# A change to a kernel

A Trainium2 kernel in Tile for eight cores. Each change is traced through the code before it is run; then its result is given, and at the end why.

## The inputs

From the reference program:

~~~python
kernel_name = 'mk_macaron_d1_jaxref_r8_71a774'
~~~

The reference program's inputs, by name, type and shape, before any split over the cores:

~~~text
L0_attn_x: bfloat16 [2, 2048, 256]
L0_attn_conv_w: bfloat16 [3, 256, 192]
L0_attn_conv_b: bfloat16 [192]
L0_attn_wq: bfloat16 [64, 8, 64]
L0_attn_bq: bfloat16 [8, 64]
L0_attn_wk: bfloat16 [64, 8, 64]
L0_attn_bk: bfloat16 [8, 64]
L0_attn_wv: bfloat16 [64, 8, 64]
L0_attn_bv: bfloat16 [8, 64]
L0_attn_wo: bfloat16 [8, 64, 64]
L0_attn_bo: bfloat16 [64]
L0_attn_proj_w: bfloat16 [64, 256]
L0_attn_proj_b: bfloat16 [256]
L0_ffn_gate_up_proj: bfloat16 [8, 352, 256]
L0_ffn_down_proj: bfloat16 [8, 256, 176]
L0_ffn_router_w: bfloat16 [8, 256]
~~~

## The kernel

This version passes the check below. Lines that stand in the diff are not repeated here, as marked.

~~~python
import numpy as np
import concourse.bass as bass
import concourse.tile as tile
from concourse import mybir
BF = mybir.dt.bfloat16
FH = mybir.dt.float16
F32 = mybir.dt.float32
ACTF = mybir.ActivationFunctionType
ALU = mybir.AluOpType
AX = mybir.AxisListType
GROUPS = [list(range(8))]
def input_shard_spec():
    return {"L0_attn_x": ("core_a", ("core_b", "hbm"), None)}
def kernel(tc, ins, outs):
    nc = tc.nc
    V, S, G, T, DS = nc.vector, nc.scalar, nc.gpsimd, nc.tensor, nc.sync
    ins = {k: v[tuple(slice(None) for _ in v.shape)] for k, v in ins.items()}
    x = ins["L0_attn_x"]
    out = outs[0][:, :, :]
    with tc.sbuf_pool(name="const", bufs=1) as cp, \
            tc.sbuf_pool(name="work", bufs=2) as wp, \
# ... lines 22 to 52 stand in the diff
        pbn = cp.tile([1, 256], BF, name="pbn")
        with nc.allow_non_contiguous_dma(reason="small bias columns"):
            DS.dma_start(out=bqv[:, 0, :], in_=ins["L0_attn_bq"].rearrange("h k -> (h k)").rearrange("(c p) -> p c", p=128))
            DS.dma_start(out=bqv[:, 1, :], in_=ins["L0_attn_bv"].rearrange("h k -> (h k)").rearrange("(c p) -> p c", p=128))
            cbs = ins["L0_attn_conv_b"]
            DS.dma_start(out=cb[0:64, 0:1], in_=cbs[64:128].unsqueeze(1))
            DS.dma_start(out=cb[64:128, 0:1], in_=cbs[64:128].unsqueeze(1))
            DS.dma_start(out=cb[0:64, 1:2], in_=cbs[0:64].unsqueeze(1))
            DS.dma_start(out=cb[64:128, 1:2], in_=cbs[128:192].unsqueeze(1))
            DS.dma_start(out=bo[:], in_=ins["L0_attn_bo"].unsqueeze(1))
            DS.dma_start(out=pbn[:], in_=ins["L0_attn_proj_b"].unsqueeze(0))
        pid = DS.partition_id()
        selt = np.zeros((8, 8), np.float32)
        for r in range(8):
            if r % 4:
                selt[r, r - 1] = 1.0
# ... lines 69 to 157 stand in the diff
                V.max(out=m8[:, t, :], in_=lg[:, t, :])
            df = wp.tile([128, n], F32, tag="df" + tag, name="df")
            V.tensor_tensor(out=df[:], in0=m8[:, :, 0], in1=m8[:, :, 1], op=ALU.subtract)
            th = wp.tile([128, n], F32, tag="th" + tag, name="th")
            S.activation(out=th[:], in_=df[:], func=ACTF.Tanh, scale=0.5)
            hi = wp.tile([128, n], F32, tag="hi" + tag, name="hi")
            V.tensor_scalar(out=hi[:], in0=th[:], scalar1=0.5, scalar2=None, op0=ALU.mult)
            lo = wp.tile([128, n], F32, tag="lo" + tag, name="lo")
            V.tensor_scalar(out=lo[:], in0=th[:], scalar1=-0.25, scalar2=0.25, op0=ALU.mult, op1=ALU.add)
            bc = lambda a: a.unsqueeze(2).broadcast_to([128, n, 8])
            g1 = wp.tile([128, n, 8], F32, tag="g1" + tag, name="g1")
            V.tensor_tensor(out=g1[:], in0=lg[:], in1=bc(m8[:, :, 0]), op=ALU.is_ge)
            g2 = wp.tile([128, n, 8], F32, tag="g2" + tag, name="g2")
            V.tensor_tensor(out=g2[:], in0=lg[:], in1=bc(m8[:, :, 1]), op=ALU.is_ge)
            V.tensor_tensor(out=g1[:], in0=g1[:], in1=bc(hi[:]), op=ALU.mult)
            V.tensor_tensor(out=g1[:], in0=g1[:], in1=bc(lo[:]), op=ALU.add)
            cwt = wp.tile([128, n, 8], FH, tag="cwt" + tag, name="cwt")
            V.tensor_tensor(out=cwt[:], in0=g1[:], in1=g2[:], op=ALU.mult)
            pt = ps([8, n, 128], FH, "t", 2)
            for t in range(n):
                T.transpose(pt[:, t, :], cwt[:, t, :], idh[:])
            cT = wp.tile([8, n * 128], FH, tag="cT" + tag, name="cT")
            V.tensor_copy(out=cT[:], in_=pt[:].rearrange("e t p -> e (t p)"))
            px = ps([128, n * 128], F32, "t", 2)
            T.matmul(px[:], lhsT=selT[:].rearrange("e a b -> e (a b)"), rhs=cT[:], start=True, stop=True)
# ... lines 183 to 415 stand in the diff
~~~

## The check

Each version is built for the chip and then run in the instruction-level simulator with its race detector on. The run must end, and the outputs must be finite and agree with the reference within bounds. A version can fail by a data race, a semaphore race, a deadlock, NaN or inf, wrong values, a read of memory that it has not written, or a refusal by the build. The simulator fills memory that was never written with NaN and refuses most reads of bytes that still belong to an earlier tile. Tile gives a tile its slot at its first write; tiles of one tag take their slots in the order in which the code first writes them, while other ready work may be reordered; a deadlock over slots is found when the kernel is built.

## Change 1, to the kernel above

~~~diff
--- before.py
+++ after.py
@@ -22,31 +22,55 @@
             tc.psum_pool(name="ps", bufs=1) as pp:
         def ps(shape, dt, tag, bufs):
             return pp.tile(shape, dt, tag=tag, bufs=bufs, name="ps_" + tag)
-        xs = cp.tile([128, 4, 256], BF, name="xs")
-        DS.dma_start(out=xs[:], in_=x.rearrange("a (t p) d -> p (a t) d", p=128))
+        wz = cp.tile([128, 512], BF, name="wz")
+        V.memset(wz[:], 0.0)
+        def ident(dt, name):
+            t = cp.tile([128, 128], dt, name=name)
+            G.memset(t[:], 0.0)
+            G.affine_select(out=t[:], in_=t[:], compare_op=ALU.not_equal, fill=1.0, base=0,
+                            pattern=[[-1, 128]], channel_multiplier=1)
+            return t
+        idb = ident(BF, "idb")
+        idh = ident(FH, "idh")
+        mh = cp.tile([128, 2], F32, name="mh")
+        V.memset(mh[:], -0.5)
+        xv = x.rearrange("a (t p) d -> p (a t) d", p=128)
+        xs = [None] * 4
+        xh = []
+        for half in (1, 0):
+            t = cp.tile([128, 2, 256], BF, name="xs%d" % half)
+            (DS if half else S).dma_start(out=t[:], in_=xv[:, half * 2:half * 2 + 2, :])
+            xs[half * 2], xs[half * 2 + 1] = t[:, 0, :], t[:, 1, :]
+        gsrc = ins["L0_ffn_gate_up_proj"].rearrange("e r d -> (e r d)").rearrange("(s p f) -> p s f", s=2, p=128)
+        wn = []
+        JC = [(0, 3), (3, 6), (6, 9), (9, 11)]
+        def load_wn(c):
+            a, b = JC[c]
+            t = cp.tile([128, 2, (b - a) * 256], BF, name="wn%d" % c)
+            (DS, S)[c % 2].dma_start(out=t[:], in_=gsrc[:, :, a * 256:b * 256])
+            wn.append(t)
+        load_wn(0)
         rwn = cp.tile([8, 256], BF, name="rwn")
         S.dma_start(out=rwn[:], in_=ins["L0_ffn_router_w"])
-        wn = cp.tile([128, 2, 11 * 256], BF, name="wn")
-        gsrc = ins["L0_ffn_gate_up_proj"].rearrange("e r d -> (e r d)").rearrange("(s p f) -> p s f", s=2, p=128)
-        for s in range(2):
-            for c in range(2):
-                lo, hi = (0, 6 * 256) if c == 0 else (6 * 256, 11 * 256)
-                (DS if s == 0 else S).dma_start(out=wn[:, s, lo:hi], in_=gsrc[:, s, lo:hi])
-        dn = cp.tile([128, 2, 8, 176], BF, name="dn")
+        load_wn(1)
+        wqkv = cp.tile([64, 3, 512], BF, name="wqkv")
+        won = cp.tile([128, 4, 64], BF, name="won")
+        pw = cp.tile([64, 256], BF, name="pw")
+        for i, n in enumerate(("wq", "wk", "wv")):
+            DS.dma_start(out=wqkv[:, i, :], in_=ins["L0_attn_" + n].rearrange("d h k -> d (h k)"))
+        load_wn(2)
+        load_wn(3)
+        S.dma_start(out=won[:], in_=ins["L0_attn_wo"].rearrange("h k o -> (h k) o").rearrange("(c p) o -> p c o", p=128))
+        S.dma_start(out=pw[:], in_=ins["L0_attn_proj_w"])
+        dn = []
         for dt in range(2):
-            DS.dma_start(out=dn[:, dt, :, :],
-                         in_=ins["L0_ffn_down_proj"][:, dt * 128:(dt + 1) * 128, :].rearrange("e p h -> p e h"))
+            t = cp.tile([128, 8, 176], BF, name="dn%d" % dt)
+            DS.dma_start(out=t[:], in_=ins["L0_ffn_down_proj"][:, dt * 128:(dt + 1) * 128, :].rearrange("e p h -> p e h"))
+            dn.append(t[:].rearrange("p e h -> p (e h)"))
         cw = cp.tile([128, 3, 2, 192], BF, name="cw")
         for t in range(3):
             DS.dma_start(out=cw[:, t, :, :],
                          in_=ins["L0_attn_conv_w"][t, :, :].rearrange("(k p) c -> p k c", p=128))
-        wqkv = cp.tile([64, 3, 512], BF, name="wqkv")
-        for i, n in enumerate(("wq", "wk", "wv")):
-            DS.dma_start(out=wqkv[:, i, :], in_=ins["L0_attn_" + n].rearrange("d h k -> d (h k)"))
-        won = cp.tile([128, 4, 64], BF, name="won")
-        DS.dma_start(out=won[:], in_=ins["L0_attn_wo"].rearrange("h k o -> (h k) o").rearrange("(c p) o -> p c o", p=128))
-        pw = cp.tile([64, 256], BF, name="pw")
-        DS.dma_start(out=pw[:], in_=ins["L0_attn_proj_w"])
         bqv = cp.tile([128, 2, 4], BF, name="bqv")
         cb = cp.tile([128, 2], BF, name="cb")
         bo = cp.tile([64, 1], BF, name="bo")
@@ -69,89 +93,68 @@
         seld = nc.inline_tensor(selt, name="halo_sel")
         hsel = cp.tile([128, 8], F32, name="hsel")
         DS.dma_start(out=hsel[:], in_=seld[bass.ds(pid, 1), :].partition_broadcast(128))
-        def ident(dt, name):
-            t = cp.tile([128, 128], dt, name=name)
-            G.memset(t[:], 0.0)
-            G.affine_select(out=t[:], in_=t[:], compare_op=ALU.not_equal, fill=1.0, base=0,
-                            pattern=[[-1, 128]], channel_multiplier=1)
-            return t
-        idb = ident(BF, "idb")
-        idh = ident(FH, "idh")
-        mh = cp.tile([128, 4], F32, name="mh")
-        V.memset(mh[:], -0.5)
+        pwm = ps([128, 512], F32, "t", 2)
+        for i in range(6):
+            T.matmul(pwm[:], lhsT=wz[:, 0:128], rhs=wz[:], start=True, stop=True)
+        def ln_stats(src, tag):
+            n = len(src)
+            st = wp.tile([128, n, 6], F32, tag="st" + tag, name="st", bufs=3)
+            mv = wp.tile([128, n, 2], F32, tag="mv" + tag, name="mv", bufs=3)
+            for t in range(n):
+                V.bn_stats(out=st[:, t, :], in_=src[t])
+                V.bn_aggr(out=mv[:, t, :], in_=st[:, t, :])
+            ve = wp.tile([128, n], F32, tag="ve" + tag, name="ve", bufs=3)
+            V.tensor_scalar(out=ve[:], in0=mv[:, :, 1], scalar1=1e-5, scalar2=None, op0=ALU.add)
+            rs = wp.tile([128, n], F32, tag="rs" + tag, name="rs", bufs=3)
+            G.tensor_tensor(out=rs[:], in0=ve[:], in1=mh[:, 0:n], op=ALU.pow)
+            return mv, rs
+        def norm(src, mv, rs, t, tag):
+            h = wp.tile([128, 256], FH, tag="h" + tag, name="h", bufs=3)
+            V.tensor_scalar(out=h[:], in0=src, scalar1=mv[:, t, 0:1], scalar2=rs[:, t:t + 1],
+                            op0=ALU.subtract, op1=ALU.mult)
+            return h
+        def transpose_h(h):
+            pt = ps([128, 2, 128], FH, "t", 2)
+            for k in range(2):
+                T.transpose(pt[:, k, :], h[:, k * 128:(k + 1) * 128], idh[:])
+            return pt
+        h1T = [cp.tile([128, 2, 256], FH, name="h1T%d" % i) for i in range(2)]
+        xT = cp.tile([128, 2, 512], BF, name="xT")
+        lnx = [None, None]
+        for half in (1, 0):
+            lnx[half] = ln_stats([xs[half * 2], xs[half * 2 + 1]], "a%d" % half)
+            for c in range(2):
+                pt = transpose_h(norm(xs[half * 2 + c], lnx[half][0], lnx[half][1], c, "a"))
+                S.copy(out=h1T[half][:, :, c * 128:(c + 1) * 128], in_=pt[:])
         selT = cp.tile([8, 8, 16], FH, name="selT")
         G.memset(selT[:], 0.0)
         G.affine_select(out=selT[:], in_=selT[:], compare_op=ALU.not_equal, fill=1.0, base=0,
                         pattern=[[-1, 8], [0, 16]], channel_multiplier=1)
-        mq = cp.tile([128, 128], BF, name="mq")
-        G.memset(mq[:], 0.0)
-        G.affine_select(out=mq[:], in_=mq[:], compare_op=ALU.is_ge, fill=-1e9, base=0,
-                        pattern=[[-1, 128]], channel_multiplier=1)
-        ms = cp.tile([128, 128], BF, name="ms")
-        G.memset(ms[:], 0.0)
-        G.affine_select(out=ms[:], in_=ms[:], compare_op=ALU.is_ge, fill=-1e9, base=0,
-                        pattern=[[1, 128]], channel_multiplier=-1)
-        onez = cp.tile([128, 2, 128], BF, name="onez")
-        G.memset(onez[:], 0.0)
-        G.memset(onez[:, 0, 0:64], 1.0)
-        G.memset(onez[:, 1, 64:128], 1.0)
         onesb = cp.tile([128, 128], BF, name="onesb")
         V.memset(onesb[:], 1.0)
-        kbd = cp.tile([128, 4, 2, 128], FH, name="kbd")
-        G.memset(kbd[:], 0.0)
-        vz = cp.tile([128, 4, 2, 128], FH, name="vz")
-        G.memset(vz[:], 0.0)
-        wqT = cp.tile([128, 4, 128], BF, name="wqT")
-        G.memset(wqT[:], 0.0)
-        wkT = cp.tile([128, 4, 2, 64], BF, name="wkT")
-        G.memset(wkT[:], 0.0)
-        wvT = cp.tile([128, 4, 2, 64], BF, name="wvT")
-        G.memset(wvT[:], 0.0)
-        def ln_stats(src, tag):
-            n = src.shape[1]
-            st = wp.tile([128, n, 6], F32, tag="st" + tag, name="st")
-            mv = wp.tile([128, n, 2], F32, tag="mv" + tag, name="mv")
-            for t in range(n):
-                V.bn_stats(out=st[:, t, :], in_=src[:, t, :])
-                V.bn_aggr(out=mv[:, t, :], in_=st[:, t, :])
-            ve = wp.tile([128, n], F32, tag="ve" + tag, name="ve")
-            V.tensor_scalar(out=ve[:], in0=mv[:, :, 1], scalar1=1e-5, scalar2=None, op0=ALU.add)
-            rs = wp.tile([128, n], F32, tag="rs" + tag, name="rs")
-            G.tensor_tensor(out=rs[:], in0=ve[:], in1=mh[:, 0:n], op=ALU.pow)
-            return mv, rs
-        rwT = cp.tile([128, 2, 8], BF, name="rwT")
-        pt = ps([128, 2, 8], BF, "t", 2)
-        for k in range(2):
-            T.transpose(pt[:, k, :], rwn[:, k * 128:(k + 1) * 128], idb[0:8, 0:8])
-        V.tensor_copy(out=rwT[:], in_=pt[:])
-        xT = cp.tile([128, 2, 512], BF, name="xT")
-        for k in range(2):
-            pt = ps([128, 512], BF, "t", 2)
-            for t in range(4):
-                T.transpose(pt[:, t * 128:(t + 1) * 128], xs[:, t, k * 128:(k + 1) * 128], idb[:])
-            S.copy(out=xT[:, k, :], in_=pt[:])
-        wT = cp.tile([128, 11, 2, 2, 128], BF, name="wT")
-        dT = cp.tile([128, 11, 256], BF, name="dT")
+        wT = [cp.tile([128, 2, 2, 128], BF, name="wT%d" % j) for j in range(11)]
+        dT = [cp.tile([128, min(4, 11 - j), 256], BF, name="dT%d" % j) for j in (0, 4, 8)]
         def wt_transpose(j):
             pt = ps([128, 2, 2, 128], BF, "t", 2)
+            w = wn[j // 3]
+            o = (j % 3) * 256
             for k in range(2):
                 for s in range(2):
-                    T.transpose(pt[:, k, s, :], wn[:, s, j * 256 + k * 128:j * 256 + (k + 1) * 128], idb[:])
+                    T.transpose(pt[:, k, s, :], w[:, s, o + k * 128:o + (k + 1) * 128], idb[:])
             src = pt[:].rearrange("p k s (e g q) -> p g (k s e) q", g=2, q=16)
-            dst = wT[:, j, :, :, :].rearrange("p g k (e q) -> p g (k e) q", q=16)
+            dst = wT[j][:].rearrange("p g k (e q) -> p g (k e) q", q=16)
             if j % 2:
                 S.copy(out=dst, in_=src)
             else:
                 V.tensor_copy(out=dst, in_=src)
-        def dn_transpose(j0, n):
+        def dn_transpose(i):
+            n = min(4, 11 - i * 4)
             pt = ps([128, n, 2, 128], BF, "t", 2)
             for jj in range(n):
                 for dt in range(2):
-                    src = dn[:, dt, :, :].rearrange("p e h -> p (e h)")
-                    T.transpose(pt[:, jj, dt, :], src[:, bass.DynSlice(j0 + jj, 128, 11)], idb[:])
-            (S.copy if j0 % 8 else V.tensor_copy)(
-                out=dT[:, j0:j0 + n, :].rearrange("p j d -> p (j d)"),
-                in_=pt[:].rearrange("p j t d -> p (j t d)"))
+                    T.transpose(pt[:, jj, dt, :], dn[dt][:, bass.DynSlice(i * 4 + jj, 128, 11)], idb[:])
+            (S.copy if i % 2 else V.tensor_copy)(
+                out=dT[i][:].rearrange("p j d -> p (j d)"), in_=pt[:].rearrange("p j t d -> p (j t d)"))
         def router(lg, n, tag):
             m8 = wp.tile([128, n, 8], F32, tag="m8" + tag, name="m8")
             for t in range(n):
@@ -183,233 +186,264 @@
             cwx = wp.tile([128, n * 128], FH, tag="cwx" + tag, name="cwx")
             S.copy(out=cwx[:], in_=px[:])
             return cwx
-        def ffn(hT, cwx, tag):
-            act = wp.tile([128, 11, 256], FH, tag="act", name="act")
+        def gate_up(hT, cwx, tag, before=None, after=None):
+            act = [wp.tile([128, min(2, 11 - j0), 256], FH, tag="act%d" % j0, name="act") for j0 in range(0, 11, 2)]
+            silus = []
             for j0 in range(0, 11, 2):
+                if before is not None:
+                    before(j0)
                 n = min(2, 11 - j0)
                 pg = ps([128, n, 256], F32, "g", 2)
                 pu = ps([128, n, 256], F32, "u", 2)
                 for pt, g in ((pg, 0), (pu, 1)):
                     for jj in range(n):
                         for k in range(2):
-                            T.matmul(pt[:, jj, :], lhsT=wT[:, j0 + jj, g, k, :], rhs=hT[:, k, :],
+                            T.matmul(pt[:, jj, :], lhsT=wT[j0 + jj][:, g, k, :], rhs=hT[:, k, :],
                                      start=(k == 0), stop=(k == 1))
                 sg = wp.tile([128, 2, 256], FH, tag="sg", name="sg", bufs=3)
-                S.activation(out=sg[:, 0:n, :], in_=pg[:], func=ACTF.Silu)
-                su = wp.tile([128, 2, 256], FH, tag="su", name="su", bufs=3)
+                silus.append(S.activation(out=sg[:, 0:n, :], in_=pg[:], func=ACTF.Silu))
+                su = wp.tile([128, 2, 256], FH, tag="su", name="su", bufs=4)
                 V.tensor_tensor(out=su[:, 0:n, :], in0=sg[:, 0:n, :], in1=pu[:], op=ALU.mult)
                 cb_ = cwx.unsqueeze(1).broadcast_to([128, n, 256])
-                G.tensor_tensor(out=act[:, j0:j0 + n, :], in0=su[:, 0:n, :], in1=cb_, op=ALU.mult)
-            return act
+                (G if j0 in (0, 4, 6) else V).tensor_tensor(out=act[j0 // 2][:], in0=su[:, 0:n, :], in1=cb_, op=ALU.mult)
+            return act, silus
         def down(act, c):
             pd = ps([128, 256], F32, "d", 2)
             for j in range(11):
-                T.matmul(pd[:], lhsT=act[:, j, c * 128:(c + 1) * 128], rhs=dT[:, j, :],
+                T.matmul(pd[:], lhsT=act[j // 2][:, j % 2, c * 128:(c + 1) * 128], rhs=dT[j // 4][:, j % 4, :],
                          start=(j == 0), stop=(j == 10))
             return pd
-        def transpose_h(h, hT, blk, c0):
-            pt = ps([128, 2, 128], FH, "t", 2)
+        rwT = cp.tile([128, 2, 8], BF, name="rwT")
+        def first_router():
+            pt = ps([128, 2, 8], BF, "t", 2)
             for k in range(2):
-                T.transpose(pt[:, k, :], h[:, k * 128:(k + 1) * 128], idh[:])
-            S.copy(out=hT[:, :, c0:c0 + 128], in_=pt[:])
-        def norm(src, mv, rs, t, tag):
-            h = wp.tile([128, 256], FH, tag="h" + tag, name="h", bufs=3)
-            V.tensor_scalar(out=h[:], in0=src, scalar1=mv[:, t, 0:1], scalar2=rs[:, t:t + 1],
-                            op0=ALU.subtract, op1=ALU.mult)
-            return h
-        mv1, rs1 = ln_stats(xs[:], "a")
-        h1T = cp.tile([128, 2, 512], FH, name="h1T")
-        for t in range(4):
-            transpose_h(norm(xs[:, t, :], mv1, rs1, t, "a"), h1T, t, t * 128)
-        pl = ps([128, 5, 8], F32, "t", 2)
-        for k in range(2):
-            T.matmul(pl[:, 4, :], lhsT=onesb[:], rhs=rwT[:, k, :], start=(k == 0), stop=(k == 1))
-        for t in range(4):
+                T.transpose(pt[:, k, :], rwn[:, k * 128:(k + 1) * 128], idb[0:8, 0:8])
+            V.tensor_copy(out=rwT[:], in_=pt[:])
             for k in range(2):
-                T.matmul(pl[:, t, :], lhsT=xT[:, k, t * 128:(t + 1) * 128], rhs=rwT[:, k, :],
-                         start=(k == 0), stop=(k == 1))
-        csw = cp.tile([128, 8], F32, name="csw")
-        V.tensor_copy(out=csw[:], in_=pl[:, 4, :])
-        lg = wp.tile([128, 4, 8], F32, name="lg")
-        V.tensor_tensor(out=lg[:], in0=mv1[:, :, 0:1].broadcast_to([128, 4, 8]),
-                        in1=csw[:].unsqueeze(1).broadcast_to([128, 4, 8]), op=ALU.mult)
-        V.tensor_tensor(out=lg[:], in0=pl[:, 0:4, :], in1=lg[:], op=ALU.subtract)
-        V.tensor_tensor(out=lg[:], in0=lg[:], in1=rs1[:].unsqueeze(2).broadcast_to([128, 4, 8]), op=ALU.mult)
-        cwx1 = router(lg, 4, "a")
-        for j in range(11):
-            wt_transpose(j)
-        for j0 in range(0, 11, 4):
-            dn_transpose(j0, min(4, 11 - j0))
-        for i, dst in ((0, wqT), (1, wkT), (2, wvT)):
-            pt = ps([128, 4, 64], BF, "t", 2)
-            for c in range(4):
-                T.transpose(pt[:, c, :], wqkv[:, i, c * 128:(c + 1) * 128], idb[0:64, 0:64])
-            if i == 0:
-                V.tensor_copy(out=dst[:, :, 0:64], in_=pt[:])
-            else:
-                V.tensor_copy(out=dst[0:64, :, 0, :], in_=pt[0:64, :, :])
-                V.tensor_copy(out=dst[64:128, :, 1, :], in_=pt[64:128, :, :])
-        pt = ps([64, 4, 128], BF, "t", 2)
-        for c in range(4):
-            T.transpose(pt[:, c, :], won[:, c, :], idb[:])
-        woT = cp.tile([64, 4, 128], BF, name="woT")
-        V.tensor_copy(out=woT[:], in_=pt[:])
+                pt = ps([128, 512], BF, "t", 2)
+                for t in range(4):
+                    T.transpose(pt[:, t * 128:(t + 1) * 128], xs[t][:, k * 128:(k + 1) * 128], idb[:])
+                S.copy(out=xT[:, k, :], in_=pt[:])
+            pl = ps([128, 5, 8], F32, "t", 2)
+            for k in range(2):
+                T.matmul(pl[:, 4, :], lhsT=onesb[:], rhs=rwT[:, k, :], start=(k == 0), stop=(k == 1))
+            for t in range(4):
+                for k in range(2):
+                    T.matmul(pl[:, t, :], lhsT=xT[:, k, t * 128:(t + 1) * 128], rhs=rwT[:, k, :],
+                             start=(k == 0), stop=(k == 1))
+            csw = cp.tile([128, 8], F32, name="csw")
+            V.tensor_copy(out=csw[:], in_=pl[:, 4, :])
+            lg = wp.tile([128, 4, 8], F32, name="lg")
+            for hh in range(2):
+                sl = slice(hh * 2, hh * 2 + 2)
+                mv, rs = lnx[hh]
+                V.tensor_tensor(out=lg[:, sl, :], in0=mv[:, :, 0:1].broadcast_to([128, 2, 8]),
+                                in1=csw[:].unsqueeze(1).broadcast_to([128, 2, 8]), op=ALU.mult)
+                V.tensor_tensor(out=lg[:, sl, :], in0=pl[:, sl, :], in1=lg[:, sl, :], op=ALU.subtract)
+                V.tensor_tensor(out=lg[:, sl, :], in0=lg[:, sl, :], in1=rs[:].unsqueeze(2).broadcast_to([128, 2, 8]), op=ALU.mult)
+            return router(lg, 4, "a")
+        wqT = cp.tile([128, 4, 128], BF, name="wqT")
+        wkT = cp.tile([128, 4, 2, 64], BF, name="wkT")
+        wvT = cp.tile([128, 4, 2, 64], BF, name="wvT")
         am = cp.tile([128, 4, 128], FH, name="am")
-        pa = ps([128, 4, 128], F32, "t", 2)
-        for c in range(4):
-            T.matmul(pa[:, c, :], lhsT=wqT[:, c, :], rhs=wkT[:, c, :, :].rearrange("p a b -> p (a b)"),
-                     start=True, stop=True)
-        S.activation(out=am[:], in_=pa[:], func=ACTF.Copy, scale=0.125)
         ub = cp.tile([128, 4], F32, name="ub")
-        pu_ = ps([128, 4], F32, "t", 2)
-        for c in range(4):
-            T.matmul(pu_[:, c:c + 1], lhsT=wkT[:, c, :, :].rearrange("p a b -> p (a b)"), rhs=bqv[:, 0, c:c + 1],
-                     start=True, stop=True)
-        V.tensor_scalar(out=ub[:], in0=pu_[:], scalar1=0.125, scalar2=None, op0=ALU.mult)
         wop = cp.tile([128, 4, 256], FH, name="wop")
         bm = cp.tile([128, 4, 256], FH, name="bm")
-        for hh in range(2):
-            pt = ps([128, 2, 256], F32, "t", 2)
-            for c in range(2):
-                T.matmul(pt[:, c, :], lhsT=woT[:, hh * 2 + c, :], rhs=pw[:], start=True, stop=True)
-            S.copy(out=wop[:, hh * 2:hh * 2 + 2, :], in_=pt[:])
-        for hh in range(2):
-            pt = ps([128, 2, 256], F32, "t", 2)
-            for c in range(2):
-                T.matmul(pt[:, c, :], lhsT=wvT[:, hh * 2 + c, :, :].rearrange("p a b -> p (a b)"),
-                         rhs=wop[:, hh * 2 + c, :], start=True, stop=True)
-            S.copy(out=bm[:, hh * 2:hh * 2 + 2, :], in_=pt[:])
-        pc = ps([128, 256], F32, "t", 2)
-        for c in range(4):
-            T.matmul(pc[:], lhsT=bqv[:, 1, c:c + 1].broadcast_to([128, 128]), rhs=wop[:, c, :],
-                     start=(c == 0), stop=False)
-        T.matmul(pc[:], lhsT=bo[:].broadcast_to([64, 128]), rhs=pw[:], start=False, stop=False)
-        T.matmul(pc[:], lhsT=onesb[0:1, :], rhs=pbn[:], start=False, stop=True)
         cst = cp.tile([128, 256], F32, name="cst")
-        V.tensor_copy(out=cst[:], in_=pc[:])
         cbf = cp.tile([128, 2], F32, name="cbf")
-        V.tensor_copy(out=cbf[:], in_=cb[:])
         cwa = cp.tile([128, 3, 2, 2, 2, 64], BF, name="cwa")
-        G.tensor_copy(out=cwa[:, :, :, 0, 0, :], in_=cw[:, :, :, 64:128])
-        G.tensor_copy(out=cwa[:, :, :, 0, 1, :], in_=cw[:, :, :, 64:128])
-        G.tensor_copy(out=cwa[:, :, :, 1, 0, :], in_=cw[:, :, :, 0:64])
-        G.tensor_copy(out=cwa[:, :, :, 1, 1, :], in_=cw[:, :, :, 128:192])
-        x1 = cp.tile([128, 4, 256], F32, name="x1")
-        xr = cp.tile([128, 4, 256], F32, name="xr")
-        x2 = cp.tile([128, 4, 256], F32, name="x2")
-        h2T = cp.tile([128, 2, 514], FH, name="h2T")
-        h3T = cp.tile([128, 2, 512], FH, name="h3T")
-        def ffn1_half(half):
-            a = ffn(h1T[:, :, half * 256:(half + 1) * 256], cwx1[:, half * 256:(half + 1) * 256], "a")
+        kbd = [cp.tile([128, 2, 128], FH, name="kbd%d" % b) for b in range(4)]
+        vb = [cp.tile([128, 65], FH, name="vb%d" % b) for b in range(4)]
+        mq = cp.tile([128, 128], BF, name="mq")
+        def attn_consts():
+            for t in (wqT, wkT, wvT):
+                G.memset(t[:], 0.0)
+            for b in range(4):
+                G.memset(kbd[b][:], 0.0)
+                G.memset(vb[b][:, 64:65], 1.0)
+            G.memset(mq[:], 0.0)
+            G.affine_select(out=mq[:], in_=mq[:], compare_op=ALU.is_ge, fill=-1e9, base=0,
+                            pattern=[[-1, 128]], channel_multiplier=1)
+        def attn_fold():
+            for i, dst in ((0, wqT), (1, wkT), (2, wvT)):
+                pt = ps([128, 4, 64], BF, "t", 2)
+                for c in range(4):
+                    T.transpose(pt[:, c, :], wqkv[:, i, c * 128:(c + 1) * 128], idb[0:64, 0:64])
+                if i == 0:
+                    V.tensor_copy(out=dst[:, :, 0:64], in_=pt[:])
+                else:
+                    V.tensor_copy(out=dst[0:64, :, 0, :], in_=pt[0:64, :, :])
+                    V.tensor_copy(out=dst[64:128, :, 1, :], in_=pt[64:128, :, :])
+            pt = ps([64, 4, 128], BF, "t", 2)
+            for c in range(4):
+                T.transpose(pt[:, c, :], won[:, c, :], idb[:])
+            woT = cp.tile([64, 4, 128], BF, name="woT")
+            S.copy(out=woT[:], in_=pt[:])
+            pa = ps([128, 4, 128], F32, "t", 2)
+            for c in range(4):
+                T.matmul(pa[:, c, :], lhsT=wqT[:, c, :], rhs=wkT[:, c, :, :].rearrange("p a b -> p (a b)"),
+                         start=True, stop=True)
+            S.activation(out=am[:], in_=pa[:], func=ACTF.Copy, scale=0.125)
+            for hh in range(2):
+                pt = ps([128, 2, 256], F32, "t", 2)
+                for c in range(2):
+                    T.matmul(pt[:, c, :], lhsT=woT[:, hh * 2 + c, :], rhs=pw[:], start=True, stop=True)
+                S.copy(out=wop[:, hh * 2:hh * 2 + 2, :], in_=pt[:])
+            for hh in range(2):
+                pt = ps([128, 2, 256], F32, "t", 2)
+                for c in range(2):
+                    T.matmul(pt[:, c, :], lhsT=wvT[:, hh * 2 + c, :, :].rearrange("p a b -> p (a b)"),
+                             rhs=wop[:, hh * 2 + c, :], start=True, stop=True)
+                S.copy(out=bm[:, hh * 2:hh * 2 + 2, :], in_=pt[:])
+        def attn_bias():
+            pu_ = ps([128, 4], F32, "t", 2)
+            for c in range(4):
+                T.matmul(pu_[:, c:c + 1], lhsT=wkT[:, c, :, :].rearrange("p a b -> p (a b)"), rhs=bqv[:, 0, c:c + 1],
+                         start=True, stop=True)
+            V.tensor_scalar(out=ub[:], in0=pu_[:], scalar1=0.125, scalar2=None, op0=ALU.mult)
+            pc = ps([128, 256], F32, "t", 2)
+            for c in range(4):
+                T.matmul(pc[:], lhsT=bqv[:, 1, c:c + 1].broadcast_to([128, 128]), rhs=wop[:, c, :],
+                         start=(c == 0), stop=False)
+            T.matmul(pc[:], lhsT=bo[:].broadcast_to([64, 128]), rhs=pw[:], start=False, stop=False)
+            T.matmul(pc[:], lhsT=onesb[0:1, :], rhs=pbn[:], start=False, stop=True)
+            S.copy(out=cst[:], in_=pc[:])
+            V.tensor_copy(out=cbf[:], in_=cb[:])
+            G.tensor_copy(out=cwa[:, :, :, 0, 0, :], in_=cw[:, :, :, 64:128])
+            G.tensor_copy(out=cwa[:, :, :, 0, 1, :], in_=cw[:, :, :, 64:128])
+            G.tensor_copy(out=cwa[:, :, :, 1, 0, :], in_=cw[:, :, :, 0:64])
+            G.tensor_copy(out=cwa[:, :, :, 1, 1, :], in_=cw[:, :, :, 128:192])
+        x1 = [cp.tile([128, 256], F32, name="x1_%d" % b) for b in range(4)]
+        xr = [cp.tile([128, 256], F32, name="xr_%d" % b) for b in range(4)]
+        x2 = [cp.tile([128, 256], F32, name="x2_%d" % b) for b in range(4)]
+        h2T = [cp.tile([128, 2, 130], FH, name="h2T%d" % b) for b in range(4)]
+        h3T = [cp.tile([128, 2, 256], FH, name="h3T%d" % b) for b in range(2)]
+        ob = [cp.tile([128, 256], BF, name="ob%d" % b) for b in range(4)]
+        hall = cp.tile([128, 8, 4], FH, name="hall")
+        hm = cp.tile([128, 4], FH, name="hm")
+        oall = [cp.tile([128, 8, 256], BF, name="oall%d" % b) for b in range(4)]
+        def ffn1_tail(act, half):
             for c in (1, 0):
                 b = half * 2 + c
-                pd = down(a, c)
-                V.tensor_tensor(out=x1[:, b, :], in0=pd[:], in1=xs[:, b, :], op=ALU.add)
-                G.tensor_tensor(out=xr[:, b, :], in0=x1[:, b, :], in1=cst[:], op=ALU.add)
-                mv, rs = ln_stats(x1[:, b:b + 1, :], "b")
-                transpose_h(norm(x1[:, b, :], mv, rs, 0, "b"), h2T, b, 2 + b * 128)
+                pd = down(act, c)
+                V.tensor_tensor(out=x1[b][:], in0=pd[:], in1=xs[b], op=ALU.add)
+                G.tensor_tensor(out=xr[b][:], in0=x1[b][:], in1=cst[:], op=ALU.add)
+                mv, rs = ln_stats([x1[b][:]], "b")
+                pt = transpose_h(norm(x1[b][:], mv, rs, 0, "b"))
+                S.copy(out=h2T[b][:, :, 2:130], in_=pt[:])
+                if b == 3:
+                    V.tensor_copy(out=hm[:].rearrange("p (k t) -> p k t", k=2), in_=pt[:, :, 126:128])
+                else:
+                    V.tensor_copy(out=h2T[b + 1][:, :, 0:2], in_=pt[:, :, 126:128])
+        exps = []
         def attention(b):
             pk = ps([128, 2, 128], F32, "t", 2)
-            for m in range(2):
+            for m in (1, 0):
                 i = 0
                 for t in range(3):
                     for k in range(2):
                         T.matmul(pk[:, m, :], lhsT=cwa[:, t, k, m, :, :].rearrange("p a b -> p (a b)"),
-                                 rhs=h2T[:, k, b * 128 + t:b * 128 + t + 128], start=(i == 0), stop=(i == 5))
+                                 rhs=h2T[b][:, k, t:t + 128], start=(i == 0), stop=(i == 5))
                         i += 1
+            qv = wp.tile([128, 128], FH, tag="qv", name="qv", bufs=4)
+            V.tensor_scalar(out=qv[:], in0=pk[:, 1, :], scalar1=cbf[:, 1:2], scalar2=None, op0=ALU.add)
             for par in range(2):
                 sl = slice(par * 64, par * 64 + 64)
-                S.activation(out=kbd[sl, b, par, :], in_=pk[sl, 0, :], func=ACTF.Identity, bias=cbf[sl, 0:1])
-            qv = wp.tile([128, 128], FH, tag="qv", name="qv")
-            V.tensor_scalar(out=qv[:], in0=pk[:, 1, :], scalar1=cbf[:, 1:2], scalar2=None, op0=ALU.add)
-            pv = ps([128, 128], FH, "t", 2)
-            T.transpose(pv[:], qv[:], idh[:])
-            V.tensor_copy(out=vz[:, b, 0, 0:64], in_=pv[:, 64:128])
-            V.tensor_copy(out=vz[:, b, 1, 64:128], in_=pv[:, 64:128])
+                S.activation(out=kbd[b][sl, par, :], in_=pk[sl, 0, :], func=ACTF.Identity, bias=cbf[sl, 0:1])
             pq = ps([128, 4, 128], F32, "t", 2)
             for c in range(4):
                 T.matmul(pq[:, c, :], lhsT=am[:, c, :], rhs=qv[:], start=True, stop=True)
-            qt = wp.tile([128, 4, 128], FH, tag="qt", name="qt")
+            qt = wp.tile([128, 4, 128], FH, tag="qt", name="qt", bufs=4)
             V.tensor_tensor(out=qt[:], in0=pq[:], in1=ub[:].unsqueeze(2).broadcast_to([128, 4, 128]), op=ALU.add)
-            mn = wp.tile([128, 4, 2], BF, tag="mn", name="mn")
+            mn = wp.tile([128, 4, 2], FH, tag="mn", name="mn", bufs=4)
             for hh in range(2):
                 p1 = ps([128, 2, 2, 128], F32, "g", 2)
                 T.matmul(p1[:].rearrange("p a b s -> p (a b) s"), lhsT=idb[:], rhs=mq[:].unsqueeze(1).broadcast_to([128, 4, 128]),
                          start=True, stop=False)
                 for c in range(2):
                     T.matmul(p1[:, c, :, :].rearrange("p a s -> p (a s)"), lhsT=qt[:, hh * 2 + c, :],
-                             rhs=kbd[:, b, :, :].rearrange("p a s -> p (a s)"), start=False, stop=(c == 1))
+                             rhs=kbd[b][:].rearrange("p a s -> p (a s)"), start=False, stop=(c == 1))
                 V.tensor_reduce(out=mn[:, hh * 2:hh * 2 + 2, :], in_=p1[:], axis=AX.X, op=ALU.max, negate=True)
-            pr = []
+            pv = ps([128, 128], FH, "t", 2)
+            T.transpose(pv[:], qv[:], idh[:])
+            S.copy(out=vb[b][:, 0:64], in_=pv[:, 64:128])
+            cx = wp.tile([128, 4, 2, 64], FH, tag="cx", name="cx", bufs=4)
             for par in range(2):
                 p2 = ps([128, 4, 128], F32, "u", 2)
-                T.matmul(p2[:], lhsT=kbd[:, b, par, :], rhs=qt[:].rearrange("p c q -> p (c q)"), start=True, stop=False)
-                T.matmul(p2[:], lhsT=idb[:], rhs=ms[:].unsqueeze(1).broadcast_to([128, 4, 128]), start=False, stop=False)
+                T.matmul(p2[:], lhsT=kbd[b][:, par, :], rhs=qt[:].rearrange("p c q -> p (c q)"), start=True, stop=False)
                 for c in range(4):
-                    T.matmul(p2[:, c, :], lhsT=mn[:, c, par:par + 1].broadcast_to([128, 128]), rhs=idb[:],
+                    T.matmul(p2[:, c, :], lhsT=mn[:, c, par:par + 1].broadcast_to([128, 128]), rhs=idh[:],
                              start=False, stop=(c == 3))
-                pp_ = wp.tile([128, 4, 128], BF, tag="P%d" % par, name="P")
-                S.activation(out=pp_[:], in_=p2[:], func=ACTF.Exp)
-                pr.append(pp_)
-            pden = ps([128, 512], F32, "t", 2)
-            pnum = ps([128, 512], F32, "d", 2)
-            for par in range(2):
-                T.matmul(pden[:], lhsT=onez[:, par, :], rhs=pr[par][:].rearrange("p c q -> p (c q)"),
-                         start=(par == 0), stop=(par == 1))
-            for par in range(2):
-                T.matmul(pnum[:], lhsT=vz[:, b, par, :], rhs=pr[par][:].rearrange("p c q -> p (c q)"),
-                         start=(par == 0), stop=(par == 1))
-            rd = wp.tile([128, 512], F32, tag="rd", name="rd")
-            V.reciprocal(out=rd[:], in_=pden[:])
-            cx = wp.tile([128, 512], FH, tag="cx", name="cx")
-            V.tensor_tensor(out=cx[:], in0=pnum[:], in1=rd[:], op=ALU.mult)
+                pr = wp.tile([128, 4, 128], BF, tag="P%d" % par, name="P", bufs=4)
+                exps.append(S.activation(out=pr[:], in_=p2[:], func=ACTF.Exp))
+                G.affine_select(out=pr[:], in_=pr[:], compare_op=ALU.is_ge, fill=0.0, base=0,
+                                pattern=[[0, 4], [1, 128]], channel_multiplier=-1)
+                pcx = ps([128, 4, 65], F32, "d", 2)
+                for c in range(4):
+                    T.matmul(pcx[:, c, :], lhsT=pr[:, c, :], rhs=vb[b][:], start=True, stop=True)
+                rd = wp.tile([128, 4], F32, tag="rd", name="rd", bufs=4)
+                V.reciprocal(out=rd[:], in_=pcx[:, :, 64])
+                V.tensor_tensor(out=cx[:, :, par, :], in0=pcx[:, :, 0:64], in1=rd[:].unsqueeze(2).broadcast_to([128, 4, 64]), op=ALU.mult)
+            pt = ps([128, 4, 128], FH, "t", 2)
+            for c in range(4):
+                T.transpose(pt[:, c, :], cx[:, c, :, :].rearrange("p a d -> p (a d)"), idh[:])
+            cxT = wp.tile([128, 4, 128], FH, tag="cxT", name="cxT", bufs=4)
+            S.copy(out=cxT[:], in_=pt[:])
             po = ps([128, 256], F32, "d", 2)
             for c in range(4):
-                T.matmul(po[:], lhsT=cx[:, c * 128:(c + 1) * 128], rhs=bm[:, c, :], start=(c == 0), stop=(c == 3))
-            V.tensor_tensor(out=x2[:, b, :], in0=po[:], in1=xr[:, b, :], op=ALU.add)
-            mv, rs = ln_stats(x2[:, b:b + 1, :], "c")
-            transpose_h(norm(x2[:, b, :], mv, rs, 0, "c"), h3T, b, b * 128)
-        ob = cp.tile([128, 4, 256], BF, name="ob")
-        def ffn2_half(half):
+                T.matmul(po[:], lhsT=cxT[:, c, :], rhs=bm[:, c, :], start=(c == 0), stop=(c == 3))
+            V.tensor_tensor(out=x2[b][:], in0=po[:], in1=xr[b][:], op=ALU.add)
+            mv, rs = ln_stats([x2[b][:]], "c")
+            pt = transpose_h(norm(x2[b][:], mv, rs, 0, "c"))
+            S.copy(out=h3T[b // 2][:, :, (b % 2) * 128:(b % 2) * 128 + 128], in_=pt[:])
+        def router2(half):
             pl2 = ps([128, 2, 8], F32, "t", 2)
             for c in range(2):
-                b = half * 2 + c
                 for k in range(2):
-                    T.matmul(pl2[:, c, :], lhsT=h3T[:, k, b * 128:(b + 1) * 128], rhs=rwT[:, k, :],
+                    T.matmul(pl2[:, c, :], lhsT=h3T[half][:, k, c * 128:(c + 1) * 128], rhs=rwT[:, k, :],
                              start=(k == 0), stop=(k == 1))
             lg2 = wp.tile([128, 2, 8], F32, tag="lg2", name="lg2")
             V.tensor_copy(out=lg2[:], in_=pl2[:])
-            cwx2 = router(lg2, 2, "b")
-            a = ffn(h3T[:, :, half * 256:(half + 1) * 256], cwx2[:], "b")
-            for c in range(2):
-                b = half * 2 + c
-                pd = down(a, c)
-                V.tensor_tensor(out=ob[:, b, :], in0=pd[:], in1=x2[:, b, :], op=ALU.add)
-        ffn1_half(1)
-        hall = cp.tile([128, 8, 4], FH, name="hall")
-        hm = cp.tile([128, 4], FH, name="hm")
-        V.tensor_copy(out=hm[:].rearrange("p (k t) -> p k t", k=2), in_=h2T[:, :, 512:514])
-        with tc.collective(replica_groups=GROUPS, shared_outs=[hall[:]], sems=1) as cc:
-            (r0,) = cc.sems
-            inc = cc.remote_dma_broadcast_einops(hall[:], hm[:], remote_sem=r0, repeat="R p f -> S p R f")
-            cc.wait_inc(r0, inc, acquire=[hall[:]])
-        ffn1_half(0)
-        hw_ = cp.tile([128, 8, 4], F32, name="hw_")
-        V.tensor_tensor(out=hw_[:], in0=hall[:], in1=hsel[:].unsqueeze(2).broadcast_to([128, 8, 4]), op=ALU.mult)
-        with nc.allow_low_precision(reason="one nonzero term"):
-            V.tensor_reduce(out=h2T[:, :, 0:2], in_=hw_[:].rearrange("p r (k t) -> p k t r", k=2), axis=AX.X, op=ALU.add)
-        for b in (3, 2):
-            attention(b)
-        ffn2_half(1)
-        for b in (1, 0):
-            attention(b)
-        ffn2_half(0)
-        oall = cp.tile([128, 8, 1024], BF, name="oall")
-        with tc.collective(replica_groups=GROUPS, shared_outs=[oall[:]], sems=1) as cc:
-            (r1,) = cc.sems
-            inc = cc.remote_dma_broadcast_einops(oall[:], ob[:].rearrange("p t d -> p (t d)"), remote_sem=r1,
-                                                 repeat="R p f -> S p R f")
-            cc.wait_inc(r1, inc, acquire=[oall[:]])
-        of = out.rearrange("a t d -> (a t) d").rearrange("(r b p) d -> p r b d", r=8, p=128)
-        for r in range(8):
-            (DS if r % 2 else S).dma_start(out=of[:, r, :, :], in_=oall[:, r, :].rearrange("p (b d) -> p b d", b=4))
+            return router(lg2, 2, "b")
+        def nosync(after, before, why):
+            tc.add_manual_dep(after.ins, before.ins.name,
+                              mybir.DependencyInfo(mybir.DependencyClass.NoSync, mybir.DependencyReason.DATA), reason=why)
+        of = out.rearrange("a t d -> (a t) d").rearrange("(r b p) d -> p b r d", r=8, p=128)
+        cwx1 = first_router()
+        attn_consts()
+        def weights(j0):
+            for j in range(j0, min(j0 + 2, 11)):
+                wt_transpose(j)
+        act, _ = gate_up(h1T[1], cwx1[:, 256:512], "a", before=weights)
+        for i in range(3):
+            dn_transpose(i)
+        attn_fold()
+        attn_bias()
+        with tc.collective(replica_groups=GROUPS, shared_outs=[hall[:]] + [o[:] for o in oall], sems=5) as cc:
+            ffn1_tail(act, 1)
+            inc = cc.remote_dma_broadcast_einops(hall[:], hm[:], remote_sem=cc.sems[4], repeat="R p f -> S p R f")
+            cc.wait_inc(cc.sems[4], inc, acquire=[hall[:]])
+            act, sil1 = gate_up(h1T[0], cwx1[:, 0:256], "a")
+            ffn1_tail(act, 0)
+            hw_ = cp.tile([128, 8, 4], F32, name="hw_")
+            V.tensor_tensor(out=hw_[:], in0=hall[:], in1=hsel[:].unsqueeze(2).broadcast_to([128, 8, 4]), op=ALU.mult)
+            with nc.allow_low_precision(reason="one nonzero term"):
+                V.tensor_reduce(out=h2T[0][:, :, 0:2], in_=hw_[:].rearrange("p r (k t) -> p k t r", k=2), axis=AX.X, op=ALU.add)
+            for b in (3, 2, 1, 0):
+                attention(b)
+            for e in exps[0:1]:
+                nosync(e, sil1[-1], "exp table after silu")
+            for half in (1, 0):
+                cwx2 = router2(half)
+                act, sil2 = gate_up(h3T[half], cwx2[:], "b")
+                if half:
+                    for e in exps:
+                        nosync(sil2[0], e, "silu table after exp")
+                for c in range(2):
+                    b = half * 2 + c
+                    pd = down(act, c)
+                    V.tensor_tensor(out=ob[b][:], in0=pd[:], in1=x2[b][:], op=ALU.add)
+                    inc = cc.remote_dma_broadcast_einops(oall[b][:], ob[b][:], remote_sem=cc.sems[b],
+                                                         repeat="R p f -> S p R f")
+                    cc.wait_inc(cc.sems[b], inc, acquire=[oall[b][:]])
+                    DS.dma_start(out=of[:, b, :, :], in_=oall[b][:])
~~~

### Trace

1. Hunks in order.
 - Hunk 1: `wz` is new; identities and `mh` (now 2 wide) move to the front. `xs` becomes two half tiles, `wn` four tiles, `dn` two; loads are reordered over `DS` and `S`.
 - Hunk 2: a six-matmul warm-up into tag "t"; `ln_stats` takes a list; `h1T` becomes two halves; `ms`, `onez`, `vz` go. `wT` becomes 11 tiles, `dT` three.
 - Hunk 3: `ffn` becomes `gate_up`. Setup is wrapped in functions; `kbd`, `x1`, `xr`, `x2`, `h2T`, `h3T`, `ob`, `oall` become lists. Softmax masks after the exponential, with a ones column in `vb` for the denominator. One collective with five semaphores replaces two, and NoSync edges are added.

2. Weight indices. `JC` gives widths 768, 768, 768, 512. For `w = wn[j // 3]`, `o = (j % 3) * 256`: j=0 reads tile 0 at 0; j=5 reads tile 1 at 512..767; j=10 reads tile 3 at 256..511. All are inside. `load_wn(0)` to `load_wn(3)` append in order, so the list index equals c.

3. Down weights. `DynSlice(i * 4 + jj, 128, 11)` has its largest start at 10, so its last element is 10+127·11 = 1407, of 8·176 = 1408. `dT` tiles hold 4, 4, 3; `down` reads `dT[j // 4][:, j % 4, :]`, and j=10 gives tile 2, row 2. `act[j // 2][:, j % 2, ...]` at j=10 gives tile 5, row 0, whose size is `min(2, 11 - 10)` = 1. Writers and readers agree.

4. Does the narrower `mh` cover its reads? `in1=mh[:, 0:n]` runs with n=2 for both "a" halves and n=1 for "b" and "c"; two columns suffice. `lnx` tiles have tags ending "a0" and "a1", one use each, so they are still held when `first_router` reads `mv` and `rs`.

5. First reads against writers. `idb` and `idh` are filled before the transposes; `selT` and `onesb` are written before `first_router()`; `rwT` inside it. `attn_consts()` zeroes `wqT`, `wkT`, `wvT`, `kbd` and fills `mq` and column 64 of `vb` before `attn_fold` or `attention`. `cst` and `cwa` come from `attn_bias()`, ahead of `ffn1_tail`. No name is read early.

6. Is every column of `h2T` written? Each block writes `h2T[b][:, :, 2:130]`. Halo columns 0:2 come from `h2T[b + 1][:, :, 0:2]`: b=2 fills 3, b=1 fills 2, b=0 fills 1; b=3 fills `hm`. Block 0 takes the `tensor_reduce` over `hw_`. The convolution reads `t:t + 128`, columns 0 through 129, matching the removed 514-column layout, and `attention` runs after both tails. Complete.

7. PSUM space. Tags "t", "g", "u", "d" have two buffers each: eight banks. `pcx` is 4·65·4 = 1040 bytes; `p1`, `p2`, `pg` and `px` are 2048; `dn_transpose` with n=4 is 1024 bf16, also 2048. No tile exceeds a bank.

8. Written bits. The Trainium skill's PSUM page says a `first_mm` clears the bank's bits, not data, and that a second open group would lose its sum. `pcx` uses four single matmuls with `start=True, stop=True`, none accumulating later. `pk` finishes all six matmuls of m=1 before m=0 begins. `p2` starts with a whole-bank write and everything after has `start=False`. No partial sum is cut.

9. Does moving the mask past the exponential change values? The old `ms` was added before Exp. Now `pr` gets `affine_select` with pattern `[[0, 4], [1, 128]]` and multiplier -1: q − k ≥ 0 keeps, otherwise 0.0. Keys are on partitions in `p2`, so that is causal. `mn` still comes from `p1` with `mq`, keeping q − s ≥ 0, so every row has a finite diagonal. Masked entries may exceed the row maximum, so Exp can exceed 1; an infinity needs an excess near 88. The scores are scaled by 0.125 and come from normalised activations, though the weights' scale is not printed. The fill replaces, it does not multiply. `mn` in fp16 enters numerator and denominator alike through the same `pr`.

10. Layout of the new context. `pcx[:, c, :]` has queries on partitions, with columns 0..63 weighted values and 64 the sum. `cx[:, :, par, :]` divides by column 64. Transposing `cx[:, c, :, :]` puts (par, d) on partitions, the same row order the old `vz` gave, and `bm[:, c, :]` is unchanged. `affine_select` on `G` touches only SBUF; `V.tensor_tensor` takes one PSUM input. Legal.

11. Two readers of one bank: in `ffn1_tail` `S.copy` and `V.tensor_copy` both read `pt`. The PSUM page warns that even two reads collide. Both are accesses to the same Tile tile, and Tile serialises same-bank pairs of two engines, so this is ordered.

12. Can slots or the NoSync edges form a cycle? `nosync(e, sil1[-1], ...)` puts the first Exp behind an earlier Silu; `nosync(sil2[0], e, ...)` puts a later Silu behind 8 Exps. All edges point back in code order. First writes per tag also follow code order: every `p1`/`p2` precedes the second layer's `pg`/`pu`, so a waiting Silu holds no slot an Exp needs. `sg` with 3 and `su` with 4 buffers are released by later readers in the same trip. The edges agree with slot order.

13. Collective. `hm` goes out on `cc.sems[4]`, each `ob[b]` on `cc.sems[b]`: one send and one wait per semaphore, so no wait is met by another transfer's increments. Each wait follows its own send on every core, so the cores stay symmetric. `hall` is read after `acquire=[hall[:]]`; each `oall[b]` has its own acquire before `DS.dma_start`. The destinations are listed in `shared_outs` before the first send. Whether other work may sit inside the context is builder behaviour that the Trainium skill does not say; the printed lines show no conflict.

14. Output: `of` is "p b r d", so `of[:, b, :, :]` is [128, 8, 256] and equals `oall[b]`. Four stores cover every row once. SBUF grows little: splits keep totals, and removed `vz`, `onez`, `ms` offset extra buffers.

15. Weighing: no line leads to a definite failure. The riskiest new access is the read of `hall` and `oall[b]` inside the still-open collective, closed by the per-buffer `wait_inc(..., acquire=...)`; next is the unmasked Exp, closed by the replacing fill and moderate scores. The forecast is a pass, with residual doubt about the long collective block.

Verdict before the run: it passes the check (chance of passing: 77 in 100).

### Result

The version produced NaN or inf.

~~~text
concourse.bass_interp.WorkerFailure: Worker process crashed during simulation: 1 (exit code 1), 2 (exit code 1), 3 (exit code 1), 4 (exit code 1), 5 (exit code 1), 6 (exit code 1), 7 (exit code 1), 8 (exit code 1)
Worker 1 raised bass_rust.NonfiniteError: dt.float32@ps_u_895_set:[[512, 128], [1, 512]]_acted has 2 nonfinite elements, 0.0030517578125%
(The other workers' errors are in this exception's `raised`, and on stderr.)
~~~

## Trying a fix

Worker 1's message names a float32 `ps_u` tile of 128 by 512 after an activation; 2 of 65536 elements is its 0.00305 percent. The only activation that reads tag "u" is the Exp over `p2` (Silu reads `pg`, tag "g"). The change drops the `ms` matmul, so a key after its query keeps its raw score. `mn` comes from `p1`, which `mq` masks, so it bounds only the allowed keys. Where a forbidden score exceeds that maximum by more than about 88, Exp overflows before `affine_select` can replace it; step 9 weighed this and judged it unlikely. The exponent of forbidden entries needs a ceiling before Exp. An unmasked maximum could underflow every allowed entry of a row, whereas a `min` on `p2` leaves allowed entries, all near or below 0, unchanged and keeps the later mask.

~~~diff
--- before.py
+++ after.py
@@ -375,4 +375,5 @@
                     T.matmul(p2[:, c, :], lhsT=mn[:, c, par:par + 1].broadcast_to([128, 128]), rhs=idh[:],
                              start=False, stop=(c == 3))
+                V.tensor_scalar(out=p2[:], in0=p2[:], scalar1=30.0, scalar2=None, op0=ALU.min)
                 pr = wp.tile([128, 4, 128], BF, tag="P%d" % par, name="P", bufs=4)
                 exps.append(S.activation(out=pr[:], in_=p2[:], func=ACTF.Exp))
~~~

Exp now sees at most 30, so its result stays near 1e13, finite in bfloat16, and the fill replaces it where the key is forbidden. Allowed entries exceed 0 only by rounding of `mn`. The clamp is an in-place float32 write by the Vector engine, which Tile orders between matmuls and Exp, and it takes no new slot. What remains is a fault in the long collective or the stores that the early stop hid. Chance of passing: 84 in 100.

The patched version passed the check.

The pass bears out the cause: with `p2` held at 30 or below, Exp stays finite. The patch cures the overflow and keeps the later mask, and the result after the fill is meant to be unchanged. It gives up no part of the change, but adds a Vector pass over each `p2` between the matmuls and Exp. No other printed Exp needs it. The patched version was not run on a chip.

## Why change 1 failed

The check fails on an inf on the way, as its text and the message show, so a later `fill=0.0` comes too late. In the first kernel `ms` put -1e9 on these scores before Exp.

On a chip only the checker objects: by the code the two inf entries lie at masked positions, and `affine_select` replaces them with 0.0 rather than multiplying, before `pcx` reads `pr` (not run).

The trace in hindsight. Step 9 found the place and dismissed it. It wrote that "an infinity needs an excess near 88", admitted that "the weights' scale is not printed", and still leaned on "scaled by 0.125" and "normalised activations". Step 15 turned this into "moderate scores", which no printed line supports. It also counted step 9's "The fill replaces, it does not multiply" as closing the matter, though the check also judges values on the way. The patched version puts into the code the bound that both steps took for granted.

Step 13 is loose as well: its waits do not run in order after the sends. Here `cc.wait_inc` only declares the count; the later reads of `hall` and `oall[b]` named in `acquire=` wait for it. The conclusion there stands. Step 8 has the PSUM rule the wrong way round: the second group's `first_mm` makes the first open group lose its partial sum; its finding about these tiles stands. Step 14's offset falls short too: `vz`, `onez` and `ms` free 2816 bytes per partition, while the four `cxT` buffers alone take 4096; this played no part in the failure.

To carry over. When a softmax mask moves from before the exponential to after it, check that the subtracted maximum also covers the masked entries; if it covers only the kept ones, the exponential can overflow, and a check that rejects inf on the way fails even when a later fill would remove it.
